# A change to a kernel

A Trainium2 kernel in raw Bass. Each change is traced through the code before it is run; then its result is given, and at the end why.

## The inputs

The reference program's inputs, by name, type and shape:

~~~text
x: float32 [8, 512, 512]
ctx_1024: float32 [8, 512, 512]
mask_BxSxS2_fk0: float32 [8, 512, 512]
L0_xattn_weights: float32 [512, 512]
L0_xattn_bias: float32 [512]
L0_ffn_weight_q: int8 [512, 512]
L0_ffn_weight_scale: float32 [512]
L0_ffn_bias: float32 [512]
~~~

## The kernel

This version passes the check below. Parts that the changes do not touch are left out, as marked.

~~~python
from contextlib import ExitStack
import concourse.bass as bass
from concourse import mybir
F32 = mybir.dt.float32
F32R = mybir.dt.float32r
BF16 = mybir.dt.bfloat16
I8 = mybir.dt.int8
I32 = mybir.dt.int32
ALU = mybir.AluOpType
ACT = mybir.ActivationFunctionType
AX_X = mybir.AxisListType.X
P = 128
D = 512
NT = D // P
BLOCK = 32
QUADS = P // BLOCK
BATCHES = 8
ROWS = 512
TILES = BATCHES * ROWS // P
PER_BATCH = ROWS // P
SCORE_DIV = 0.72
LN_EPS = 1e-5
QUANT_EPS = 1e-6
QMAX = 127.0
ROUND_MAGIC = 1.5 * 2.0 ** 23
BODY = 2 * PER_BATCH
PHASE = PER_BATCH
HEAD = -PER_BATCH
LOOP_FIRST = PER_BATCH
LOOPS = (TILES - 2 * PER_BATCH) // BODY
TAIL = LOOP_FIRST + LOOPS * BODY
TAIL_STEPS = PER_BATCH + 2
FILLS = 9
WARM_UPS = 7
BETWEEN = 3
LAST_WARM_UPS = 8
BY_PE_ROWS = 2
SUMS_FROM = PER_BATCH + 1
START_GAP = 96
BY_PE = TAIL - 2
LAST = TILES - 1
HALF = D // 2
def exists(base, n):
    return not isinstance(base, int) or 0 <= base + n < TILES
def last_batch(base):
    return isinstance(base, int) and base == TAIL
def in_loop(base):
    return not isinstance(base, int)
def steady(base, d):
    return not isinstance(base, int) or 0 < base + d < TAIL
def slot(n, ring):
    return (PHASE + n) % ring
def wait_count(eng, sem, base, n):
    if isinstance(base, int):
        if base + n > 0:
            eng.wait_ge(sem, base + n)
    else:
        assert LOOP_FIRST + n > 0
        eng.wait_ge(sem, base + n)
def wait_dma(eng, sems, base, n):
    ring = len(sems)
    uses = (PHASE + n) // ring + 1
    eng.wait_ge(sems[slot(n, ring)], base * (16 // ring) + (16 * uses - PHASE * (16 // ring)))
def wait_pair(eng, sems, base, n):
    uses = (PHASE + n) // 4
    eng.wait_ge(sems[slot(n, 4) // 2], base * (4 * QUADS) + (16 * uses - 4 * PHASE) * QUADS)
def wait_blocks(eng, sems, base, n):
    eng.wait_ge(sems[slot(n, 2)], base * (8 * QUADS) + 8 * QUADS * (n - n % 2))
def wait_rows(eng, sems, base, n):
    if isinstance(base, int):
        if base + n >= BY_PE_ROWS:
            eng.wait_ge(sems[slot(n, 2)], 16 * ((base + n) // 2))
    else:
        assert LOOP_FIRST + n >= BY_PE_ROWS
        eng.wait_ge(sems[slot(n, 2)], base * 8 + 16 * (n // 2))
def run_steps(eng, step, tail_steps=TAIL_STEPS):
    for d in range(PER_BATCH, BODY):
        step(HEAD, d)
    with eng.Fori(0, LOOPS) as pair:
        base = eng.snap(pair * BODY + LOOP_FIRST)
        for d in range(BODY):
            step(base, d)
    for d in range(tail_steps):
        step(TAIL, d)
def xattn_ffn_kernel(nc, x, ctx_rows, mask, weights, attn_bias, weight_q, weight_scale, ffn_bias, out):
# ... lines 86 to 89 left out
    norm_rows = nc.dram_tensor("norm_rows", [TILES * P, D], F32, kind="Internal").ap()
    with ExitStack() as stack:
        def sb(name, shape, dt=F32):
            return stack.enter_context(nc.sbuf_tensor(name, shape, dt))
        def bank(name):
            return stack.enter_context(nc.psum_tensor(name, [P, D], F32))
        def sem(name):
            return stack.enter_context(nc.semaphore(name))
        def sems(name, n):
            return [sem(f"{name}{i}") for i in range(n)]
# ... lines 100 to 111 left out
        identity16 = sb("identity16", [P, P], BF16)
# ... lines 113 to 119 left out
        bias_terms = sb("bias_terms", [P, D])
        bias_terms_hi = sb("bias_terms_hi", [P, D], F32R)
        bias_terms_lo = sb("bias_terms_lo", [P, D], F32R)
# ... lines 123 to 127 left out
        wscale_wide = sb("wscale_wide", [P, D])
# ... lines 129 to 140 left out
        x1_neg = sb("x1_neg", [P, 2, D])
        x1_round = sb("x1_round", [P, 2, D])
        x1_int = sb("x1_int", [P, 2, D], BF16)
        xq_t = sb("xq_t", [P, 2, NT, P], BF16)
# ... lines 145 to 165 left out
        x_scale = sb("x_scale", [P, 4])
        neg_gain = sb("neg_gain", [P, 4])
        last_stats2 = sb("last_stats2", [P, 2, 6])
        last_x1_plus = ct_raw[:, 0, :, :].rearrange("p t q -> p (t q)")
        last_out = ct_raw[:, 1, :, :].rearrange("p t q -> p (t q)")
# ... lines 171 to 174 left out
        ps_pt = bank("ps_pt")
        ps_attn = bank("ps_attn")
        ps_ut = bank("ps_ut")
        ps_ffn = bank("ps_ffn")
        first_ct_banks = [ps_ct, ps_vw, ps_pt, ps_attn]
        first_vw_banks = [ps_vw, ps_attn, ps_ut, ps_ffn]
        last_attn_banks = [ps_vw, ps_ct]
        last_ffn_banks = [ps_attn, ps_xt]
        x_loaded = sems("x_loaded", 8)
        x_blocks_loaded = sems("x_blocks_loaded", 2)
        ctx_loaded = sems("ctx_loaded", 2)
        mask_loaded = sems("mask_loaded", 4)
        out_stored = sems("out_stored", 2)
        last_stored = sem("last_stored")
        first_ctx_loaded = sems("first_ctx_loaded", PER_BATCH)
# ... lines 190 to 201 left out
        bias_terms_ready = sem("bias_terms_ready")
        bias_hi_ready = sem("bias_hi_ready")
        bias_lo_ready = sem("bias_lo_ready")
# ... lines 205 to 215 left out
        ut_done = sem("ut_done")
# ... lines 217 to 255 left out
        x1_int_ready = sem("x1_int_ready")
        xq_t_ready = sem("xq_t_ready")
# ... lines 258 to 263 left out
        last_x1_round_ready = sem("last_x1_round_ready")
        last_x1_int_ready = sem("last_x1_int_ready")
        last_stats2_ready = sem("last_stats2_ready")
        last_ffn_out_ready = sem("last_ffn_out_ready")
        last_out_ready = sem("last_out_ready")
        def col(tile, n):
            k = slot(n, 4)
            return tile[:, k:k + 1]
        def summed(base, n):
            return exists(base, n) and (not isinstance(base, int) or base + n >= SUMS_FROM)
        def batch_of(n):
            return slot(n, BODY) // PER_BATCH
        def is_tile(base, n, tile):
            return isinstance(base, int) and base + n == tile
        def ffn_bank(base, n):
            return ps_scores if is_tile(base, n, LAST - 1) else ps_ffn
        def half_of(h):
            return slice(h * HALF, (h + 1) * HALF)
        def flat(ap):
            return ap.rearrange("p t d -> p (t d)")
        block = stack.enter_context(nc.Block())
        @block.sync
        def _(sp):
            def load_x(tile, k):
                sp.dma_start(x_in[:, k, :], x_rows[bass.ds(tile, P), :]).then_inc(x_loaded[k], 16)
            def load_blocks(into, src, row, n, tiles, loaded):
                k = slot(n, 4)
                rows = src[bass.ds(row, tiles * P), :].rearrange("(a i) d -> i a d", i=BLOCK)
                for b in range(QUADS):
                    blocks = into[b * BLOCK:(b + 1) * BLOCK, k:k + tiles, :]
                    sp.dma_start(blocks.rearrange("i t (a c) -> i (t a) c", a=QUADS),
                                 rows[:, :, b * P:(b + 1) * P]).then_inc(loaded[k // 2], 16)
            def load_rows(base, n, row):
                quads = norm_rows[bass.ds(row, P), :].rearrange("(a i) d -> i a d", i=BLOCK)
                wait_rows(sp, norm_rows_stored, base, n)
                for b in range(QUADS):
                    blocks = x_blocks[b * BLOCK:(b + 1) * BLOCK, slot(n, 4), :]
                    sp.dma_start(blocks.rearrange("i (a c) -> i a c", a=QUADS),
                                 quads[:, :, b * P:(b + 1) * P]).then_inc(x_blocks_loaded[slot(n, 2)], 16)
            def load_mask(tile, k):
                sp.dma_start(mask_in[:, k, :], mask_rows[bass.ds(tile, P), :]).then_inc(mask_loaded[k], 16)
# ... lines 305 to 323 left out
            def load_ffn_constants():
                sp.dma_start(ffn_bias_wide[:, :], ffn_bias.rearrange("(a d) -> a d", a=1).to_broadcast([P, D])) \
                    .then_inc(ffn_bias_loaded, 16)
                sp.dma_start(wscale_wide[:, :], weight_scale.rearrange("(a d) -> a d", a=1).to_broadcast([P, D])) \
                    .then_inc(wscale_loaded, 16)
            def step(base, d, row):
                n = d + 4
                if n % 2 == 0 and exists(base, n) and not is_tile(base, n, PER_BATCH) \
                        and not is_tile(base, n, PER_BATCH + 2):
                    wait_count(sp, ct_raw_ready, base, n - 4 + 2 - PER_BATCH)
                    load_blocks(ctx_in, ctx_flat, row + n * P, n, 2, ctx_loaded)
                n = d + 1
                if is_tile(base, n, BY_PE_ROWS):
                    sp.wait_ge(w_lo_ready, NT)
                    sp.wait_ge(bias_terms_ready, NT)
                if exists(base, n) and not is_tile(base, n, 1):
                    load_rows(base, n, row + n * P)
                n = d + 4
                if exists(base, n):
                    wait_count(sp, x1_ready, base, n - 8 + 1)
                    load_x(row + n * P, slot(n, 8))
                n = d + 2
                if exists(base, n):
                    wait_count(sp, probs_ready, base, n - 4 + 1)
                    load_mask(row + n * P, slot(n, 4))
                if is_tile(base, d, 1):
                    load_ffn_constants()
                if is_tile(base, d, 1):
                    sp.wait_ge(wq_rows_ready, 1)
                    for o in range(NT):
                        sp.dma_start_transpose(wq_t[:, :, o * P:(o + 1) * P], wq_rows[:, o, :]) \
                            .then_inc(wq_turned, 16)
                if exists(base, d - 2) and not last_batch(base):
                    wait_count(sp, x1_int_ready, base, d - 2 + 1)
                    wait_count(sp, ffn_done, base, d - 2 - 1)
                    sp.nop(nofuse=True)
                    k = slot(d, 2)
                    sp.dma_start_transpose(xq_t[:, k, :, :], x1_int[:, k, :]).then_inc(xq_t_turned[k], 16)
                n = d - 4
                if is_tile(base, n, LAST):
                    for h in range(2):
                        sp.wait_ge(last_out_ready, h + 1)
                        sp.dma_start(out_rows[LAST * P:TILES * P, half_of(h)], last_out[:, half_of(h)]) \
                            .then_inc(last_stored, 16)
                elif last_batch(base) and not is_tile(base, n, TAIL - PER_BATCH):
                    wait_count(sp, out_ready, base, n + 1)
                    k = slot(n, 2)
                    sp.dma_start(out_rows[bass.ds(row + n * P, P), :], out_tile[:, k, :]) \
                        .then_inc(out_stored[k], 16)
# ... lines 373 to 379 left out
            for d in range(TAIL_STEPS + 2):
                step(TAIL, d, TAIL * P)
            sp.wait_ge(out_stored[0], 16 * (TILES // 2))
            sp.wait_ge(out_stored[1], 16 * (TILES // 2 - 1))
            sp.wait_ge(last_stored, 2 * 16)
        @block.tensor
        def _(pe):
            def warm_up(bank_, products):
                for _ in range(products):
                    nc.tensor.matmul(bank_[:, 0:P], ones[:, :], ones[:, :], start=True, stop=True)
            def transpose4(bank_, src, done, eye=identity):
                for t in range(NT):
                    last = nc.tensor.transpose(bank_[:, t * P:(t + 1) * P], src[:, t * P:(t + 1) * P], eye[:, :])
                last.then_inc(done, 1)
            def product3(bank_, lhs_hi, lhs_lo, rhs_hi, rhs_lo, done, before=None):
                for t in range(NT):
                    if before:
                        before(t)
                    nc.tensor.matmul(bank_, lhs_hi(t), rhs_hi(t), start=(t == 0), stop=False)
                    nc.tensor.matmul(bank_, lhs_hi(t), rhs_lo(t), start=False, stop=False)
                    last = nc.tensor.matmul(bank_, lhs_lo(t), rhs_hi(t), start=False, stop=(t == NT - 1))
                last.then_inc(done, 1)
            def first_scores():
                for h in range(2):
                    def pass_(lhs, rhs, first=False, last=False):
                        for t in range(NT):
                            product = nc.tensor.matmul(ps_scores[:, half_of(h)], lhs[:, 0, t, :],
                                                       rhs[:, 0, t, half_of(h)], start=(first and t == 0),
                                                       stop=(last and t == NT - 1))
                        return product
# ... lines 410 to 417 left out
            def ctx_times_w(base, n, bank_):
                j = slot(n, PER_BATCH)
                half = batch_of(n)
                product3(bank_[:, :], lambda t: ct_hi[:, half, t, j * P:(j + 1) * P],
                         lambda t: ct_lo[:, half, t, j * P:(j + 1) * P],
                         lambda t: w_hi[:, t, :], lambda t: w_lo[:, t, :], vw_done,
                         before=(lambda t: pe.wait_ge(w_lo_ready, t + 1)) if is_tile(base, n, 0) else None)
            def add_bias_terms():
                pe.wait_ge(ones_r_ready, 1)
                pe.wait_ge(bias_lo_ready, 1)
                pe.wait_ge(vw_lo_ready, 2)
                nc.tensor.matmul(ps_attn[:, :], ones_r[:, :], bias_terms_hi[:, :], start=True, stop=False)
                nc.tensor.matmul(ps_attn[:, :], ones_r[:, :], bias_terms_lo[:, :], start=False,
                                 stop=True).then_inc(bias_w_done, 1)
            def turn_row_tile(n, done):
                pe.wait_ge(x_norm_ready, n + 1)
                for i in range(NT):
                    last = nc.tensor.transpose(ps_xt[:, i * P:(i + 1) * P],
                                               x_norm[:, slot(n, 2), :].rearrange("p (c t) -> p t c", t=NT)[:, i, :],
                                               identity[:, :])
                last.then_inc(done, 1)
# ... lines 439 to 452 left out
            def step(base, d):
# ... lines 454 to 462 left out
                        wait_count(pe, ct_lo_ready, base, d + PER_BATCH)
                    wait_count(pe, probs_ready, base, d)
                    product3(ps_scores[:, :], lambda t: xt_hi[:, k, t, :], lambda t: xt_lo[:, k, t, :],
                             lambda t: ct_hi[:, half, t, :], lambda t: ct_lo[:, half, t, :], scores_done)
                def turn_integers(n):
                    if is_tile(base, n, LAST):
                        pe.wait_ge(last_x1_int_ready, 1)
                    else:
                        wait_count(pe, x1_int_ready, base, n + 1)
                    if not is_tile(base, n, BY_PE):
                        pe.wait_ge(xq_t_ready, base + n - BY_PE)
                    transpose4(ps_ut[:, :].bitcast(BF16), x1_int[:, slot(n, 2), :], ut_done, identity16)
                def turn_probs(n):
                    wait_count(pe, probs_ready, base, n + 1)
                    wait_count(pe, pt_lo_ready, base, n)
                    transpose4(ps_pt, probs[:, slot(n, 2), :], pt_done)
                def turn_last_probs(t):
                    if t == NT // 2:
                        turn_probs(LAST - TAIL)
                def attend_last(k1, half1):
                    pe.wait_ge(pt_hi_ready, TILES)
                    for h in range(2):
                        into = last_attn_banks[h][:, 0:HALF]
                        for t in range(NT):
                            nc.tensor.matmul(into, pt_hi[:, k1, t, :], vw_hi[:, half1, t, half_of(h)],
                                             start=(t == 0), stop=False)
                            nc.tensor.matmul(into, pt_hi[:, k1, t, :], vw_lo[:, half1, t, half_of(h)],
                                             start=False, stop=False)
                        pe.wait_ge(pt_lo_ready, TILES)
                        for t in range(NT):
                            last = nc.tensor.matmul(into, pt_lo[:, k1, t, :], vw_hi[:, half1, t, half_of(h)],
                                                    start=False, stop=(t == NT - 1))
                        last.then_inc(last_attn_done, 1)
                def attend(n):
                    k1 = slot(n, 2)
                    half1 = batch_of(n)
                    if is_tile(base, n, LAST):
                        attend_last(k1, half1)
                        return
                    wait_count(pe, pt_lo_ready, base, n + 1)
                    if slot(n, PER_BATCH) == 0:
                        wait_count(pe, vw_lo_ready, base, n + PER_BATCH)
                    wait_count(pe, x1_ready, base, n)
                    if is_tile(base, n, 0):
                        pe.wait_ge(bias_w_ready, 1)
                    product3(ps_attn[:, :], lambda t: pt_hi[:, k1, t, :], lambda t: pt_lo[:, k1, t, :],
                             lambda t: vw_hi[:, half1, t, :], lambda t: vw_lo[:, half1, t, :], attn_done,
                             before=turn_last_probs if is_tile(base, n, LAST - 1) else None)
                def feed_forward(n):
                    if last_batch(base):
                        pe.wait_ge(xq_t_ready, base + n + 1 - BY_PE)
                    else:
                        if is_tile(base, n, 0):
                            pe.wait_ge(wq_turned, 16 * NT)
                        wait_dma(pe, xq_t_turned, base, n)
                    if is_tile(base, n, LAST):
                        for h in range(2):
                            for t in range(NT):
                                last = nc.tensor.matmul(last_ffn_banks[h][:, 0:HALF], xq_t[:, slot(n, 2), t, :],
                                                        wq_t[:, t, half_of(h)], start=(t == 0), stop=(t == NT - 1))
                            last.then_inc(last_ffn_done, 1)
                        return
                    if not is_tile(base, n, LAST - 1):
                        wait_count(pe, ffn_out_ready, base, n)
                    for t in range(NT):
                        last = nc.tensor.matmul(ffn_bank(base, n)[:, :], xq_t[:, slot(n, 2), t, :], wq_t[:, t, :],
                                                start=(t == 0), stop=(t == NT - 1))
                    last.then_inc(ffn_done, 1)
                if last_batch(base):
                    if d > 0 and exists(base, d):
                        feed_forward(d - 3)
                    if exists(base, d - 1):
                        attend(d - 1)
                    if exists(base, d + 1):
                        turn_probs(d)
                        turn_integers(d - 2)
                    if is_tile(base, d - 1, LAST):
                        turn_integers(d - 3)
                        feed_forward(d - 3)
                        warm_up(ps_pt, LAST_WARM_UPS)
                        turn_integers(d - 2)
                    if is_tile(base, d - 2, LAST):
# ... lines 545 to 560 left out
                if exists(base, d + 4):
                    n = d + 4
                    wait_count(pe, ct_lo_ready, base, n + 1)
                    wait_count(pe, vw_lo_ready, base, n if not is_tile(base, n, PER_BATCH) else d + 1)
                    ctx_times_w(base, n, ps_vw)
                if is_tile(base, d - 2, 0):
# ... lines 567 to 569 left out
        def _(act):
            def split_ctx(n, whole):
                j = slot(n, PER_BATCH)
                nc.scalar.activation(ct_hi[:, batch_of(n), :, j * P:(j + 1) * P], whole,
                                     ACT.Copy).then_inc(ct_hi_ready, 1)
            def normalise(base, n):
                k = slot(n, 4)
                wait_count(act, norm1_ready, base, n + 1)
                if exists(base, n - 2) and not is_tile(base, n - 2, 0) and not is_tile(base, n - 2, 1):
                    wait_rows(act, norm_rows_stored, base, n - 2)
                nc.scalar.activation(x_norm[:, slot(n, 2), :], x_in[:, slot(n, 8), :], ACT.Identity,
                                     bias=norm1[:, k, 1:2], scale=norm1[:, k, 0:1]).then_inc(x_norm_ready, 1)
            def add_up_x(base, n):
                wait_dma(act, x_loaded, base, n)
                if is_tile(base, n, SUMS_FROM):
                    act.wait_ge(xt_lo_ready, BY_PE_ROWS)
                nc.scalar.activation(ps_xt[:, :], x_in[:, slot(n, 8), :], ACT.Identity,
                                     accum_out=col(x_sum, n)).then_inc(x_sum_ready, 1)
            def add_up_squares(base, n):
                wait_count(act, neg_mean_ready, base, n + 1 - SUMS_FROM)
                nc.scalar.activation(ps_xt[:, :], x_in[:, slot(n, 8), :], ACT.Square,
                                     bias=scaled1[:, slot(n, 4), 0:1], scale=1.0,
                                     accum_out=col(x_squares, n)).then_inc(x_squares_ready, 1)
            def store_rows(base, n, row):
                wait_count(act, x_norm_ready, base, n + 1)
                act.dma_start(norm_rows[bass.ds(row, P), :], x_norm[:, slot(n, 2), :]).then_inc(norm_rows_stored[slot(n, 2)], 16)
            def split_x(n, whole):
                nc.scalar.activation(flat(xt_hi[:, slot(n, 2), :, :]), whole, ACT.Copy).then_inc(xt_hi_ready, 1)
            def split_vw(base, n, bank_):
                wait_count(act, vw_done, base, n + 1)
                nc.scalar.activation(vw_hi[:, batch_of(n), slot(n, PER_BATCH), :], bank_[:, :],
                                     ACT.Copy).then_inc(vw_hi_ready, 1)
            act.wait_ge(ones_ready, 1)
            nc.scalar.activation(ones_r[:, :], ones[:, :], ACT.Copy).then_inc(ones_r_ready, 1)
            for t in range(PER_BATCH):
                if t == 1:
                    normalise(HEAD, PER_BATCH)
                if t == PER_BATCH // 2:
                    act.wait_ge(first_xt_done, 1)
                    split_x(PER_BATCH, ps_xt[:, :])
                act.wait_ge(first_ct_done, t + 1)
                split_ctx(PER_BATCH + t, first_ct_banks[t][:, :].rearrange("p (t k) -> p t k", t=NT))
            for t in range(NT):
                act.wait_ge(w_loaded[t], 16)
                nc.scalar.activation(w_hi[:, t, :], w_raw[:, t, :], ACT.Copy).then_inc(w_hi_ready, 1)
            normalise(HEAD, PER_BATCH + 1)
            def step(base, d):
                def clear_integers(n):
                    act.wait_ge(ut_done, base + n + 1 - BY_PE)
                    wait_count(act, ffn_done, base, n - 1)
                    nc.scalar.activation(flat(xq_t[:, slot(n, 2), :, :]), ps_ut[:, :].bitcast(BF16)[:, 0:D],
                                         ACT.Copy).then_inc(xq_t_ready, 1)
                def round_integers(n):
                    wait_count(act, neg_gain_ready, base, n + 1)
                    nc.scalar.activation(x1_round[:, slot(n, 2), :], x1_neg[:, slot(n, 2), :], ACT.Identity,
                                         bias=round_magic[:, 0:1], scale=col(neg_gain, n)).then_inc(x1_round_ready, 1)
                def store_integers(n):
                    wait_count(act, x1_round_ready, base, n + 1)
                    if not isinstance(base, int) or base + n - 2 < BY_PE:
                        if exists(base, n - 2):
                            wait_dma(act, xq_t_turned, base, n - 2)
                    else:
                        act.wait_ge(ut_done, base + n - 1 - BY_PE)
                    nc.scalar.activation(x1_int[:, slot(n, 2), :], x1_round[:, slot(n, 2), :], ACT.Copy,
                                         bias=-ROUND_MAGIC).then_inc(x1_int_ready, 1)
                def split_next_ctx(n):
                    wait_count(act, ct_raw_ready, base, n + 1 - PER_BATCH)
                    split_ctx(n, ct_raw[:, slot(n, 2), :, :])
                if is_tile(base, d, 1):
# ... lines 639 to 641 left out
                if exists(base, d):
                    wait_count(act, neg_max_ready, base, d + 1)
                    nc.scalar.activation(ps_scores[:, :], ps_scores[:, :], ACT.Exp, bias=col(neg_max, d),
                                         scale=1.0, accum_out=col(prob_sum, d)).then_inc(exp_ready, 1)
                n = d - 3
                if exists(base, n) and not last_batch(base):
                    wait_count(act, out_ready, base, n + 1)
                    act.dma_start(out_rows[bass.ds((base + n) * P, P), :], out_tile[:, slot(n, 2), :]) \
                        .then_inc(out_stored[slot(n, 2)], 16)
                if is_tile(base, d, 0):
                    normalise(base, d + 2)
                    store_rows(base, d + 2, (base + d + 2) * P)
                    for t in range(2):
                        split_vw(base, d + t, first_vw_banks[t])
                    act.wait_ge(bias_terms_ready, NT)
                    nc.scalar.activation(bias_terms_hi[:, :], bias_terms[:, :], ACT.Copy).then_inc(bias_hi_ready, 1)
                    act.wait_ge(first_xt_done, 2)
                    split_x(d + 1, ps_xt[:, :])
                    split_next_ctx(d + 5)
                elif exists(base, d + 1):
                    wait_count(act, xt_raw_ready, base, d + 2 - BY_PE_ROWS)
                    split_x(d + 1, flat(xt_raw[:, slot(d + 1, 2), :, :]))
                if summed(base, d + 4):
                    add_up_x(base, d + 4)
                def centre(n):
                    wait_count(act, meanvar2_ready, base, n + 1)
                    nc.scalar.activation(x1_neg[:, slot(n, 2), :], x1[:, slot(n, 2), :], ACT.Identity,
                                         bias=meanvar2[:, slot(n, 4), 0:1], scale=-1.0).then_inc(x1_neg_ready, 1)
                if is_tile(base, d - 1, LAST):
                    clear_integers(d - 3)
                    centre(d - 1)
                if last_batch(base) and d > 0 and not is_tile(base, d - 2, LAST):
                    round_integers(d - 2)
                    if not is_tile(base, d, LAST):
                        store_integers(d - 2)
                late = last_batch(base) and exists(base, d + 1)
                if last_batch(base) and not exists(base, d):
                    clear_integers(d - 2)
                if exists(base, d):
                    wait_count(act, pt_done, base, d + 1)
                    nc.scalar.activation(flat(pt_hi[:, slot(d, 2), :, :]), ps_pt[:, :],
                                         ACT.Copy).then_inc(pt_hi_ready, 1)
                if is_tile(base, d, LAST):
                    store_integers(d - 2)
                if late:
                    clear_integers(d - 2)
                if is_tile(base, d, 0):
                    for t in range(2, PER_BATCH):
                        split_vw(base, d + t, first_vw_banks[t])
                    act.wait_ge(bias_w_done, 1)
                    nc.scalar.activation(bias_w[:, :], ps_attn[:, :], ACT.Copy).then_inc(bias_w_ready, 1)
                if summed(base, d + 4):
                    add_up_squares(base, d + 4)
# ... lines 695 to 707 left out
        def _(dve):
            def lo_part(lo, whole, hi, ready):
                nc.vector.tensor_tensor(lo, whole, hi.bitcast(F32), ALU.subtract).then_inc(ready, 1)
            def split_x(base, n, whole):
                wait_count(dve, xt_hi_ready, base, n + 1)
                lo_part(flat(xt_lo[:, slot(n, 2), :, :]), whole, flat(xt_hi[:, slot(n, 2), :, :]), xt_lo_ready)
            def turn_x(base, n):
                wait_blocks(dve, x_blocks_loaded, base, n)
                wait_count(dve, xt_lo_ready, base, n - 1)
                turn_blocks(xt_raw[:, slot(n, 2), :, :], x_blocks[:, slot(n, 4), :], xt_raw_ready)
            def turn_blocks(into, blocks, ready):
                nc.vector.transpose(into.rearrange("p t (a i) -> p t a i", a=QUADS),
                                    blocks.rearrange("p (a j t) -> p t a j", a=QUADS, t=NT)).then_inc(ready, 1)
            def split_first_ctx(t):
                dve.wait_ge(ct_hi_ready, t + 1)
                lo_part(ct_lo[:, batch_of(PER_BATCH + t), :, t * P:(t + 1) * P],
                        first_ct_banks[t][:, :].rearrange("p (t k) -> p t k", t=NT),
                        ct_hi[:, batch_of(PER_BATCH + t), :, t * P:(t + 1) * P], ct_lo_ready)
            def turn_ctx(base, n):
                wait_pair(dve, ctx_loaded, base, n)
                wait_count(dve, ct_lo_ready, base, n - 1)
                turn_blocks(ct_raw[:, slot(n, 2), :, :], ctx_in[:, slot(n, 4), :], ct_raw_ready)
            def split_vw(base, n, bank_):
                j = slot(n, PER_BATCH)
                wait_count(dve, vw_hi_ready, base, n + 1)
                lo_part(vw_lo[:, batch_of(n), j, :], bank_[:, :], vw_hi[:, batch_of(n), j, :], vw_lo_ready)
            def x_statistics(base, n):
                wait_dma(dve, x_loaded, base, n)
                nc.vector.bn_stats(stats1[:, slot(n, 4), :], x_in[:, slot(n, 8), :]).then_inc(stats1_ready, 1)
                wait_count(dve, stats1_ready, base, n + 1)
            def x_mean_var(n):
                nc.vector.bn_aggr(meanvar1[:, slot(n, 4), :], stats1[:, slot(n, 4), :]).then_inc(meanvar1_ready, 1)
# ... lines 740 to 760 left out
            def step(base, d):
                def scale_ffn(n):
                    wait_count(dve, ffn_done, base, n + 1)
                    wait_count(dve, x_scale_ready, base, n + 1)
                    if is_tile(base, n, 0):
                        dve.wait_ge(wscale_loaded, 16)
                    wait_count(dve, out_ready, base, n - 1)
                    nc.vector.scalar_tensor_tensor(out=ffn_out[:, slot(n, 2), :], in0=ffn_bank(base, n)[:, :],
                                                   scalar=col(x_scale, n), in1=wscale_wide[:, :], op0=ALU.mult,
                                                   op1=ALU.mult).then_inc(ffn_out_ready, 1)
                def split_probs(n):
                    wait_count(dve, pt_hi_ready, base, n + 1)
                    lo_part(flat(pt_lo[:, slot(n, 2), :, :]), ps_pt[:, :], flat(pt_hi[:, slot(n, 2), :, :]),
                            pt_lo_ready)
                def largest(n):
                    wait_count(dve, x1_neg_ready, base, n + 1)
                    nc.vector.tensor_reduce(col(abs_max, n), x1_neg[:, slot(n, 2), :], AX_X, ALU.max,
                                            apply_absolute_value=True).then_inc(abs_max_ready, 1)
                def gains(n):
                    wait_count(dve, abs_max_ready, base, n + 1)
                    wait_count(dve, rstd2_ready, base, n + 1)
                    nc.vector.tensor_scalar(col(q_range, n), col(abs_max, n), col(rstd2, n), QUANT_EPS,
                                            ALU.mult, ALU.max).then_inc(q_range_ready, 1)
                    wait_count(dve, q_range_ready, base, n + 1)
                    nc.vector.reciprocal(col(inv_range, n), col(q_range, n)).then_inc(inv_range_ready, 1)
                    nc.vector.tensor_scalar(col(x_scale, n), col(q_range, n), 1.0 / QMAX, None,
                                            ALU.mult).then_inc(x_scale_ready, 1)
                    wait_count(dve, inv_range_ready, base, n + 1)
                    nc.vector.tensor_scalar(col(neg_gain, n), col(inv_range, n), col(rstd2, n), -QMAX,
                                            ALU.mult, ALU.mult).then_inc(neg_gain_ready, 1)
                def quantisation(n):
                    largest(n)
                    gains(n)
                def residual_last(h):
                    n = LAST - TAIL
                    if h == 0:
                        dve.wait_ge(x_plus_ready, TILES)
                        dve.wait_ge(inv_sum_ready, TILES)
                        dve.wait_ge(x1_plus_ready, TILES - 2)
                    dve.wait_ge(last_attn_done, h + 1)
                    nc.vector.scalar_tensor_tensor(out=x1[:, slot(n, 2), half_of(h)],
                                                   in0=last_attn_banks[h][:, 0:HALF], scalar=col(inv_sum, n),
                                                   in1=x_in[:, slot(n, 8), half_of(h)],
                                                   op0=ALU.mult, op1=ALU.add).then_inc(last_x1_ready, 1)
                    dve.wait_ge(last_x1_ready, h + 1)
                    nc.vector.bn_stats(last_stats2[:, h, :],
                                       x1[:, slot(n, 2), half_of(h)]).then_inc(last_stats2_ready, 1)
                def aggregate_last():
                    n = LAST - TAIL
                    dve.wait_ge(last_stats2_ready, 2)
                    nc.vector.bn_aggr(meanvar2[:, slot(n, 4), :],
                                      last_stats2.rearrange("p h s -> p (h s)")).then_inc(meanvar2_ready, 1)
                def round_last():
                    n = LAST - TAIL
                    dve.wait_ge(neg_gain_ready, TILES)
                    nc.vector.tensor_scalar(x1_round[:, slot(n, 2), :], x1_neg[:, slot(n, 2), :], col(neg_gain, n),
                                            ROUND_MAGIC, ALU.mult, ALU.add).then_inc(last_x1_round_ready, 1)
                    dve.wait_ge(last_x1_round_ready, 1)
                    dve.wait_ge(ut_done, TILES - 2 - BY_PE)
                    nc.vector.tensor_scalar(x1_int[:, slot(n, 2), :], x1_round[:, slot(n, 2), :], ROUND_MAGIC, None,
                                            ALU.subtract).then_inc(last_x1_int_ready, 1)
                def finish_last():
                    n = LAST - TAIL
                    dve.wait_ge(x1_plus_ready, TILES)
                    for h in range(2):
                        dve.wait_ge(last_ffn_done, h + 1)
                        nc.vector.scalar_tensor_tensor(out=last_out[:, half_of(h)], in0=last_ffn_banks[h][:, 0:HALF],
                                                       scalar=col(x_scale, n), in1=wscale_wide[:, half_of(h)],
                                                       op0=ALU.mult, op1=ALU.mult).then_inc(last_ffn_out_ready, 1)
                        dve.wait_ge(last_ffn_out_ready, h + 1)
                        nc.vector.tensor_tensor(last_out[:, half_of(h)], last_out[:, half_of(h)],
                                                last_x1_plus[:, half_of(h)], ALU.add).then_inc(last_out_ready, 1)
                def turn_tiles():
                    if exists(base, d + 4) and not is_tile(base, d, 1) and not is_tile(base, d, 2):
                        turn_ctx(base, d + 4)
                    if exists(base, d + 1) and last_batch(base):
                        turn_x(base, d + 1)
                turn_tiles()
# ... lines 839 to 860 left out
                if exists(base, d):
                    wait_count(dve, exp_ready, base, d + 1)
                    wait_dma(dve, mask_loaded, base, d)
                    nc.vector.tensor_tensor(probs[:, slot(d, 2), :], ps_scores[:, :], mask_in[:, slot(d, 4), :],
                                            ALU.mult).then_inc(probs_ready, 1)
                if is_tile(base, d, 1):
                    x_statistics(base, d + 3)
                if is_tile(base, d, 0):
                    x_mean_var(d + 3)
                if exists(base, d) and not steady(base, d):
                    nc.vector.reciprocal(col(inv_sum, d), col(prob_sum, d)).then_inc(inv_sum_ready, 1)
                if is_tile(base, d, 0):
                    for t in range(2):
                        split_vw(base, d + t, first_vw_banks[t])
                    dve.wait_ge(bias_hi_ready, 1)
                    lo_part(bias_terms_lo[:, :], bias_terms[:, :], bias_terms_hi[:, :], bias_lo_ready)
                    turn_ctx(base, d + 5)
                    split_x(base, d + 1, ps_xt[:, :])
                elif exists(base, d + 1):
                    split_x(base, d + 1, flat(xt_raw[:, slot(d + 1, 2), :, :]))
                if is_tile(base, d, 1):
                    x_mean_var(d + 3)
                if last_batch(base) and d > 0 and exists(base, d):
                    scale_ffn(d - 3)
                if is_tile(base, d - 1, LAST):
                    residual_last(1)
                    aggregate_last()
                    gains(d - 2)
                elif exists(base, d - 1):
# ... lines 890 to 896 left out
                    nc.vector.scalar_tensor_tensor(out=x1[:, slot(n, 2), :], in0=ps_attn[:, :], scalar=col(inv_sum, n),
                                                   in1=x_in[:, slot(n, 8), :], op0=ALU.mult,
                                                   op1=ALU.add).then_inc(x1_ready, 1)
                    wait_count(dve, x1_ready, base, n + 1)
                    nc.vector.bn_stats(stats2[:, slot(n, 4), :], x1[:, slot(n, 2), :]).then_inc(stats2_ready, 1)
                    wait_count(dve, stats2_ready, base, n + 1)
                    if steady(base, d):
                        nc.vector.reciprocal(col(inv_sum, d), col(prob_sum, d)).then_inc(inv_sum_ready, 1)
                        nc.vector.bn_aggr(meanvar2[:, slot(n, 4), :],
                                          stats2[:, slot(n, 4), :]).then_inc(meanvar2_ready, 1)
                if exists(base, d - 2) and not last_batch(base) and not is_tile(base, d - 2, 0):
                    scale_ffn(d - 2)
                if exists(base, d - 1) and not is_tile(base, d - 1, LAST) and not steady(base, d):
                    n = d - 1
                    nc.vector.bn_aggr(meanvar2[:, slot(n, 4), :], stats2[:, slot(n, 4), :]).then_inc(meanvar2_ready, 1)
                if exists(base, d) and not is_tile(base, d, LAST):
                    split_probs(d)
                if is_tile(base, d, 0):
                    for t in range(2, PER_BATCH):
                        split_vw(base, d + t, first_vw_banks[t])
                if exists(base, d - 1) and not last_batch(base):
                    quantisation(d - 1)
                if is_tile(base, d, 0):
                    turn_ctx(base, d + 6)
# ... lines 921 to 928 left out
        def _(pool):
            nc.gpsimd.memset(ones[:, :], 1.0).then_inc(ones_ready, 1)
            nc.gpsimd.memset(identity[:, :], 0.0).then_inc(fills_done, 1)
            nc.gpsimd.memset(minus_half[:, :], -0.5).then_inc(fills_done, 1)
            nc.gpsimd.memset(round_magic[:, :], ROUND_MAGIC).then_inc(fills_done, 1)
            nc.gpsimd.memset(scale1[:, 0:1], -1.0).then_inc(fills_done, 1)
            nc.gpsimd.memset(scale1[:, 1:2], SCORE_DIV ** 2).then_inc(fills_done, 1)
# ... lines 936 to 942 left out
            pool.wait_ge(identity_ready, 1)
            nc.gpsimd.tensor_copy(identity16[:, :], identity[:, :]).then_inc(identity16_ready, 1)
            def norm_factors(base, n):
                k = slot(n, 4)
# ... lines 947 to 971 left out
                def add_up(n):
                    wait_count(pool, ffn_out_ready, base, n + 1)
                    wait_count(pool, x1_plus_ready, base, n + 1)
                    if not isinstance(base, int) or base + n >= 2:
                        wait_dma(pool, out_stored, base, n - 2)
                    nc.gpsimd.tensor_tensor(out_tile[:, slot(n, 2), :], ffn_out[:, slot(n, 2), :],
                                            x1_plus[:, slot(n, 2), :], ALU.add).then_inc(out_ready, 1)
                def split_next_ctx(n):
                    j = slot(n, PER_BATCH)
                    wait_count(pool, ct_hi_ready, base, n + 1)
                    nc.gpsimd.tensor_tensor(ct_lo[:, batch_of(n), :, j * P:(j + 1) * P], ct_raw[:, slot(n, 2), :, :],
                                            ct_hi[:, batch_of(n), :, j * P:(j + 1) * P].bitcast(F32),
                                            ALU.subtract).then_inc(ct_lo_ready, 1)
# ... lines 985 to 1032 left out
_INS = ['x', 'ctx_1024', 'mask_BxSxS2_fk0', 'L0_xattn_weights', 'L0_xattn_bias', 'L0_ffn_weight_q',
        'L0_ffn_weight_scale', 'L0_ffn_bias']
def kernel(**inputs):
# ... lines 1036 to 1041 left out
    for name in _INS:
# ... lines 1043 to 1046 left out
        args.append(nc.dram_tensor(f"in_{name}_dram", a.shape, _mybir.dt.from_np(a.dtype), kind="ExternalInput").ap())
    shape = arrays["in_x_dram"].shape
    args.append(nc.dram_tensor("out_0_dram", shape, _mybir.dt.from_np(_np.dtype("float32")),
# ... lines 1050 to 1054 left out
~~~

## The check

Each version is built for the chip and then run in the instruction-level simulator with its race detector on. The run must end, and the outputs must be finite and agree with the reference within bounds. A version can fail by a data race, a semaphore race, a deadlock, NaN or inf, wrong values, a read of memory that it has not written, or a refusal by the build. The simulator fills memory that was never written with NaN and refuses most reads of bytes that still belong to an earlier tile.

## Change 1, to the kernel above

~~~diff
--- before.py
+++ after.py
@@ -37,7 +37,7 @@
 BY_PE_ROWS = 2
 SUMS_FROM = PER_BATCH + 1
 START_GAP = 96
-BY_PE = TAIL - 2
+BY_PE = TAIL
 LAST = TILES - 1
 HALF = D // 2
 def exists(base, n):
@@ -353,7 +353,7 @@
                     for o in range(NT):
                         sp.dma_start_transpose(wq_t[:, :, o * P:(o + 1) * P], wq_rows[:, o, :]) \
                             .then_inc(wq_turned, 16)
-                if exists(base, d - 2) and not last_batch(base):
+                if exists(base, d - 2) and (in_loop(base) or base + d - 2 < BY_PE):
                     wait_count(sp, x1_int_ready, base, d - 2 + 1)
                     wait_count(sp, ffn_done, base, d - 2 - 1)
                     sp.nop(nofuse=True)
@@ -466,9 +466,16 @@
                              lambda t: ct_hi[:, half, t, :], lambda t: ct_lo[:, half, t, :], scores_done)
                 def turn_integers(n):
                     if is_tile(base, n, LAST):
-                        pe.wait_ge(last_x1_int_ready, 1)
-                    else:
-                        wait_count(pe, x1_int_ready, base, n + 1)
+                        pe.wait_ge(xq_t_ready, base + n - BY_PE)
+                        for h in range(2):
+                            pe.wait_ge(last_x1_int_ready, h + 1)
+                            for t in range(h * NT // 2, (h + 1) * NT // 2):
+                                turned = nc.tensor.transpose(ps_ut[:, :].bitcast(BF16)[:, t * P:(t + 1) * P],
+                                                             x1_int[:, slot(n, 2), t * P:(t + 1) * P],
+                                                             identity16[:, :])
+                            turned.then_inc(ut_done, 1)
+                        return
+                    wait_count(pe, x1_int_ready, base, n + 1)
                     if not is_tile(base, n, BY_PE):
                         pe.wait_ge(xq_t_ready, base + n - BY_PE)
                     transpose4(ps_ut[:, :].bitcast(BF16), x1_int[:, slot(n, 2), :], ut_done, identity16)
@@ -509,7 +516,7 @@
                              lambda t: vw_hi[:, half1, t, :], lambda t: vw_lo[:, half1, t, :], attn_done,
                              before=turn_last_probs if is_tile(base, n, LAST - 1) else None)
                 def feed_forward(n):
-                    if last_batch(base):
+                    if isinstance(base, int) and base + n >= BY_PE:
                         pe.wait_ge(xq_t_ready, base + n + 1 - BY_PE)
                     else:
                         if is_tile(base, n, 0):
@@ -518,6 +525,8 @@
                     if is_tile(base, n, LAST):
                         for h in range(2):
                             for t in range(NT):
+                                if t == NT // 2:
+                                    pe.wait_ge(xq_t_ready, base + n + 2 - BY_PE)
                                 last = nc.tensor.matmul(last_ffn_banks[h][:, 0:HALF], xq_t[:, slot(n, 2), t, :],
                                                         wq_t[:, t, half_of(h)], start=(t == 0), stop=(t == NT - 1))
                             last.then_inc(last_ffn_done, 1)
@@ -529,12 +538,15 @@
                                                 start=(t == 0), stop=(t == NT - 1))
                     last.then_inc(ffn_done, 1)
                 if last_batch(base):
-                    if d > 0 and exists(base, d):
+                    if d > 0 and exists(base, d) and not is_tile(base, d - 2, TAIL):
                         feed_forward(d - 3)
                     if exists(base, d - 1):
                         attend(d - 1)
+                    if is_tile(base, d - 2, TAIL):
+                        feed_forward(d - 3)
                     if exists(base, d + 1):
                         turn_probs(d)
+                    if is_tile(base, d - 2, BY_PE):
                         turn_integers(d - 2)
                     if is_tile(base, d - 1, LAST):
                         turn_integers(d - 3)
@@ -613,10 +625,19 @@
                 act.wait_ge(w_loaded[t], 16)
                 nc.scalar.activation(w_hi[:, t, :], w_raw[:, t, :], ACT.Copy).then_inc(w_hi_ready, 1)
             normalise(HEAD, PER_BATCH + 1)
+            act.wait_ge(bias_terms_ready, NT)
+            nc.scalar.activation(bias_terms_hi[:, :], bias_terms[:, :], ACT.Copy).then_inc(bias_hi_ready, 1)
             def step(base, d):
                 def clear_integers(n):
                     act.wait_ge(ut_done, base + n + 1 - BY_PE)
                     wait_count(act, ffn_done, base, n - 1)
+                    if is_tile(base, n, LAST):
+                        for h in range(2):
+                            act.wait_ge(ut_done, base + n + 1 + h - BY_PE)
+                            nc.scalar.activation(flat(xq_t[:, slot(n, 2), h * NT // 2:(h + 1) * NT // 2, :]),
+                                                 ps_ut[:, :].bitcast(BF16)[:, half_of(h)],
+                                                 ACT.Copy).then_inc(xq_t_ready, 1)
+                        return
                     nc.scalar.activation(flat(xq_t[:, slot(n, 2), :, :]), ps_ut[:, :].bitcast(BF16)[:, 0:D],
                                          ACT.Copy).then_inc(xq_t_ready, 1)
                 def round_integers(n):
@@ -653,8 +674,6 @@
                     store_rows(base, d + 2, (base + d + 2) * P)
                     for t in range(2):
                         split_vw(base, d + t, first_vw_banks[t])
-                    act.wait_ge(bias_terms_ready, NT)
-                    nc.scalar.activation(bias_terms_hi[:, :], bias_terms[:, :], ACT.Copy).then_inc(bias_hi_ready, 1)
                     act.wait_ge(first_xt_done, 2)
                     split_x(d + 1, ps_xt[:, :])
                     split_next_ctx(d + 5)
@@ -674,7 +693,7 @@
                     round_integers(d - 2)
                     if not is_tile(base, d, LAST):
                         store_integers(d - 2)
-                late = last_batch(base) and exists(base, d + 1)
+                late = is_tile(base, d - 2, BY_PE)
                 if last_batch(base) and not exists(base, d):
                     clear_integers(d - 2)
                 if exists(base, d):
@@ -813,23 +832,25 @@
                 def round_last():
                     n = LAST - TAIL
                     dve.wait_ge(neg_gain_ready, TILES)
-                    nc.vector.tensor_scalar(x1_round[:, slot(n, 2), :], x1_neg[:, slot(n, 2), :], col(neg_gain, n),
-                                            ROUND_MAGIC, ALU.mult, ALU.add).then_inc(last_x1_round_ready, 1)
-                    dve.wait_ge(last_x1_round_ready, 1)
-                    dve.wait_ge(ut_done, TILES - 2 - BY_PE)
-                    nc.vector.tensor_scalar(x1_int[:, slot(n, 2), :], x1_round[:, slot(n, 2), :], ROUND_MAGIC, None,
-                                            ALU.subtract).then_inc(last_x1_int_ready, 1)
+                    for h in range(2):
+                        nc.vector.tensor_scalar(x1_round[:, slot(n, 2), half_of(h)], x1_neg[:, slot(n, 2), half_of(h)],
+                                                col(neg_gain, n), ROUND_MAGIC, ALU.mult,
+                                                ALU.add).then_inc(last_x1_round_ready, 1)
+                        dve.wait_ge(last_x1_round_ready, h + 1)
+                        dve.wait_ge(ut_done, TILES - 2 - BY_PE)
+                        nc.vector.tensor_scalar(x1_int[:, slot(n, 2), half_of(h)], x1_round[:, slot(n, 2), half_of(h)],
+                                                ROUND_MAGIC, None, ALU.subtract).then_inc(last_x1_int_ready, 1)
                 def finish_last():
                     n = LAST - TAIL
                     dve.wait_ge(x1_plus_ready, TILES)
                     for h in range(2):
                         dve.wait_ge(last_ffn_done, h + 1)
-                        nc.vector.scalar_tensor_tensor(out=last_out[:, half_of(h)], in0=last_ffn_banks[h][:, 0:HALF],
-                                                       scalar=col(x_scale, n), in1=wscale_wide[:, half_of(h)],
-                                                       op0=ALU.mult, op1=ALU.mult).then_inc(last_ffn_out_ready, 1)
+                        nc.vector.tensor_tensor(last_out[:, half_of(h)], last_ffn_banks[h][:, 0:HALF],
+                                                wscale_wide[:, half_of(h)], ALU.mult).then_inc(last_ffn_out_ready, 1)
                         dve.wait_ge(last_ffn_out_ready, h + 1)
-                        nc.vector.tensor_tensor(last_out[:, half_of(h)], last_out[:, half_of(h)],
-                                                last_x1_plus[:, half_of(h)], ALU.add).then_inc(last_out_ready, 1)
+                        nc.vector.scalar_tensor_tensor(out=last_out[:, half_of(h)], in0=last_out[:, half_of(h)],
+                                                       scalar=col(x_scale, n), in1=last_x1_plus[:, half_of(h)],
+                                                       op0=ALU.mult, op1=ALU.add).then_inc(last_out_ready, 1)
                 def turn_tiles():
                     if exists(base, d + 4) and not is_tile(base, d, 1) and not is_tile(base, d, 2):
                         turn_ctx(base, d + 4)
@@ -870,17 +891,17 @@
                 if exists(base, d) and not steady(base, d):
                     nc.vector.reciprocal(col(inv_sum, d), col(prob_sum, d)).then_inc(inv_sum_ready, 1)
                 if is_tile(base, d, 0):
+                    dve.wait_ge(bias_hi_ready, 1)
+                    lo_part(bias_terms_lo[:, :], bias_terms[:, :], bias_terms_hi[:, :], bias_lo_ready)
                     for t in range(2):
                         split_vw(base, d + t, first_vw_banks[t])
-                    dve.wait_ge(bias_hi_ready, 1)
-                    lo_part(bias_terms_lo[:, :], bias_terms[:, :], bias_terms_hi[:, :], bias_lo_ready)
                     turn_ctx(base, d + 5)
                     split_x(base, d + 1, ps_xt[:, :])
                 elif exists(base, d + 1):
                     split_x(base, d + 1, flat(xt_raw[:, slot(d + 1, 2), :, :]))
                 if is_tile(base, d, 1):
                     x_mean_var(d + 3)
-                if last_batch(base) and d > 0 and exists(base, d):
+                if last_batch(base) and d > 0 and exists(base, d) and not is_tile(base, d - 2, TAIL):
                     scale_ffn(d - 3)
                 if is_tile(base, d - 1, LAST):
                     residual_last(1)
@@ -911,6 +932,8 @@
                     nc.vector.bn_aggr(meanvar2[:, slot(n, 4), :], stats2[:, slot(n, 4), :]).then_inc(meanvar2_ready, 1)
                 if exists(base, d) and not is_tile(base, d, LAST):
                     split_probs(d)
+                if is_tile(base, d - 2, TAIL):
+                    scale_ffn(d - 3)
                 if is_tile(base, d, 0):
                     for t in range(2, PER_BATCH):
                         split_vw(base, d + t, first_vw_banks[t])
~~~

### Trace

1. The hunks, in order:
   - `BY_PE` moves from `TAIL - 2` to `TAIL`. With TILES = 32 and LOOPS = 3, TAIL = 28, so 26 becomes 28.
   - SP: the DMA transpose into `xq_t` now runs while tile `base + d - 2 < BY_PE` (`xq_t_turned`).
   - PE `turn_integers`: the last tile is turned in two halves of `ps_ut`, with one `ut_done` each.
   - PE `feed_forward`: the choice between `xq_t_ready` and `xq_t_turned` goes by tile; the last tile gets a second wait at `t == NT // 2`.
   - PE tail: tile 27's feed moves behind `attend`; `turn_integers(d - 2)` runs only for tile 28.
   - ACT: `bias_terms_hi` moves into the prelude; `clear_integers` splits the last tile in halves; `late` is true only for tile 28.
   - DVE: `round_last` is halved; `finish_last` reorders its two multiplies; `bias_terms_lo` goes before `split_vw`; `scale_ffn` of tile 27 moves after `split_probs`.

2. SP transposes. Does each tile get exactly one turn? HEAD is -4 with d from 4, the loop covers bases 4, 12, 20, and TAIL adds d = 0 and 1, giving tiles 26 and 27. At d = 2, `base + d - 2 < BY_PE` is 28 < 28, false. For tile 27 SP waits `x1_int_ready` >= 28 and `ffn_done` >= 26, so tile 25's product, the last reader of slot 1, has ended. The `out_ready` >= 26 wait of that step comes later in the code, so it does not hold the transpose.

3. `wait_dma(xq_t_turned, 28, n)`: n = -2 gives 28*8 + 32 - 32 = 224, which is 14 transposes in slot 0 (tiles 0 to 26). n = -1 gives 224 for slot 1 (tiles 1 to 27). n = -3 gives 208, tile 25. Each wait is a whole multiple of 16, and the next DMA of a slot starts only after the previous one has been consumed. Counts agree.

4. ACT `store_integers`. Tile 28 waits for the DMA of tile 26, since `base + n - 2 < BY_PE`; tile 29 waits for the DMA of tile 27; tile 30 waits `ut_done` >= 28+2-1-28 = 1, tile 28's turn. The reader of each `x1_int` slot is finished before the overwrite.

5. Are tiles 28 to 31 turned and cleared once each? PE: d = 2 turns 28; d = 4 turns 29, feeds 29, warms up, turns 30. The d = 5 body (part of `step`) is left out, and tile 31's turn belongs there. ACT: `late` at d = 2 clears 28; d = 4 clears 29 and then 30; d = 5 clears 31. `xq_t_ready` reaches 1, 2, 3, then 4 and 5. `feed_forward` waits for 1, 2, 3, then 4, and 5 at t = 2. The last feed reads groups 0 and 1 after 4, and groups 2 and 3 after 5. These match.

6. Does the tail close a cycle? At d = 2 PE does `attend(1)`, feeds tile 27 (waits `xq_t_turned` and `ffn_out_ready` >= 27, tile 26, scaled at DVE d = 1), turns probs 30, then turns integers 28. ACT stores integers 28 before `pt_hi` of tile 30 and clears 28 afterwards, so it needs PE only in that order. DVE runs tile 29's residual, `split_probs(2)`, then `scale_ffn(-1)` with `ffn_done` >= 28, already issued by PE. PE at d = 3 needs `ffn_out_ready` >= 28, given at the end of DVE's d = 2. No printed wait closes a cycle. Pool's tail calls are left out.

7. Overwrite of `xq_t`: ACT clearing tile 28 waits `ffn_done` >= 27, tile 26's product. Tile 29 waits 28, tile 30 waits 29, tile 31 waits 30. The previous user of each slot is done.

8. `bias_terms_hi` in the prelude: `act.wait_ge(bias_terms_ready, NT)` now stands before all ACT steps. Can the producer depend on an ACT step? Its lines are left out, so nothing follows from this. DVE's `bias_hi_ready` wait is satisfied by the ACT prelude, and `add_bias_terms` still waits `bias_lo_ready`.

9. `round_last`: for h = 0 and 1, DVE writes a half of `x1_round`, waits `last_x1_round_ready` >= h + 1, waits `ut_done` >= 30 - 28 = 2 (tile 29, the last reader of slot 1), writes a half of `x1_int` and increments. Values 1 and 2 are each met by one known increment. PE takes column groups 0 and 1 after the first and 2 and 3 after the second, so no unwritten integer is read.

10. `finish_last`: `tensor_tensor` has one PSUM and one SBUF input; the `scalar_tensor_tensor` after it reads only SBUF, behind `last_ffn_out_ready` >= h + 1. Multiplication by `x_scale` after `wscale_wide` gives the same product up to rounding. Both are legal VectorE forms.

11. The split of `ps_ut` for tile 31. PE, h = 0: transposes into bf16 columns 0 to 255, then `turned.then_inc(ut_done, 1)`, making 4. PE, h = 1: `pe.wait_ge(last_x1_int_ready, h + 1)`, then transposes into columns 256 to 511. ACT, h = 0: `act.wait_ge(ut_done, base + n + 1 + h - BY_PE)`, which is 4, then it reads `ps_ut[:, :].bitcast(BF16)[:, half_of(h)]`, columns 0 to 255, and makes `xq_t_ready` 4.

12. Does anything order ACT's first read and PE's second write? The bytes differ: 0 to 511 against 512 to 1023 of the partition. Both lie in the one 2 KiB bank of `ps_ut`, on all 128 partitions. PE's only wait between the halves is `last_x1_int_ready` >= 2, which DVE raises after work that depends on neither the ACT read nor `xq_t_ready` >= 4. `xq_t_ready` >= 3 was waited before h = 0 and covers tile 30 only.

13. The Trainium skill's PSUM page says that two engines on the same bank and quadrant at the same time collide, even at disjoint columns, and that guarding must be by bank and quadrant rather than by address. So the disjoint columns do not close this. Could DVE's delay separate them? ACT's read may begin when `ut_done` reaches 4, while DVE independently finishes half 1; a delay is timing, and ACT may also be held by `ffn_done` >= 30 and read later still. No semaphore orders the pair.

14. The other halved paths: `last_attn_banks` is `[ps_vw, ps_ct]` and `last_ffn_banks` is `[ps_attn, ps_xt]`, so DVE's read of half 0 and PE's write of half 1 use different banks there. Only `ps_ut` shares a bank. The transposes clear written-bits of the bank but not data, so values in half 0 would survive.

15. Weighing: the re-numbering from 26 to 28, the waits and the new operands close on the printed lines; the left-out producer of `bias_terms` leaves a small doubt about a hang. The one fault found is ACT reading `ps_ut` while PE may write the same bank, with no semaphore between them. The forecast is a data race of the PSUM bank kind, at tile 31.

Verdict before the run: it fails with a data race (chance of passing: 23 in 100).

### Result

The version failed with a data race.

~~~text
PsumBankConflict: PSUM bank conflict (core 0): Activation READ(ps_ut) and the earlier PE WRITE(ps_ut) both use PSUM bank 6, partitions 0-31, and nothing orders them: the earlier instruction is PE instruction #1484 and engine Activation is only synchronized with PE instructions through #1482.
Prior Instruction I-1515 :  PE Matmult out=[dt.bfloat16@ps_ut_set+384:[[1024, 128], [1, 128]]] in=[dt.bfloat16@identity16_set:[[128, 128], [1, 128]], dt.bfloat16@x1_int_set+896:[[1024, 128], [1, 128]]] start_tensor_calc=True stop_tensor_calc=True is_transpose=True tile_size=(128, 128) tile_position=(0, 0)  update:S[ut_done]++1
Current Instruction I-2101 : ACT Activation wait:S[ut_done]>=4 out=[dt.bfloat16@xq_t_set+512:[[1024, 128], [1, 256]]] in=[dt.bfloat16@ps_ut_set:[[1024, 128], [1, 256]], 0, 1, 0] func=ActivationFunctionType.Copy  update:S[xq_t_ready]++1
~~~

## Trying a fix

Steps 12 and 13 found it: PE #1484 is the half 1 transpose of `ps_ut`, bank 6, and ACT's read at `ut_done` >= 4 covers only #1482. PE's second half needs `xq_t_ready` >= 4; this keeps both halves and needs no spare bank.

~~~diff
--- before.py
+++ after.py
@@ -467,6 +467,6 @@
                 def turn_integers(n):
                     if is_tile(base, n, LAST):
-                        pe.wait_ge(xq_t_ready, base + n - BY_PE)
                         for h in range(2):
+                            pe.wait_ge(xq_t_ready, base + n + h - BY_PE)
                             pe.wait_ge(last_x1_int_ready, h + 1)
                             for t in range(h * NT // 2, (h + 1) * NT // 2):
~~~

The waits become 3 and 4, so ACT's first read ends before PE writes half 1, and `ut_done` reaches 5 only afterwards. ACT's first clear needs `ut_done` >= 4 and `ffn_done` >= 30; tile 29's product was issued at d = 4, so no cycle appears in the printed lines. The left-out d = 5 code and the producer of `bias_terms` leave a smaller risk of a hidden second fault. Chance of passing: 86 in 100.

The patched version passed the check.

The pass confirms that ordering PE's second half behind ACT's first read removes the conflict, and that the extra wait closes no cycle; the patched version was not run on a chip. It cures the fault: the order added is the one that the shared bank needs. It gives up the overlap of ACT's first copy with PE's second pair of transposes. Sending half 1 to `ps_pt`, in writer and reader, might be another place to mend; the left-out d = 5 lines may use that bank.

## Why change 1 failed

The deciding rule is one bank and quadrant, not one address; the Trainium skill's PSUM page states it, and the check applies it. In the kernel before the change, `transpose4` raised `ut_done` once after all four transposes, so ACT's read began after the last write. A chip can be harmed: overlapping accesses raise `PSUM_COLLISION` and can return wrong data (not run).

The trace in hindsight. The forecast was right, by the real cause; steps 11 to 13 decided it. Step 13 has one false aside: "ACT may also be held by `ffn_done` >= 30". PE feeds tile 29, raising `ffn_done` to 30, before it turns tile 30, which raises `ut_done` to 3. Matmuls complete in program order, and ACT waits for `ut_done` >= 4 first, so the `ffn_done` wait is already met. The missing order does not depend on it. Step 5 placed tile 31's turn in left-out lines; the message's ACT wait at 4 supports the count. Step 8 left the producer of `bias_terms` open; the patched version keeps that prelude and passed, so no hang arises there in the simulator.

To carry over. When a PSUM handoff is split so that a reader starts on the first part while TensorE still writes the second, check that the parts lie in different banks or different quadrants, or that a semaphore orders them; disjoint columns of one bank and quadrant are not enough.
